# A change to a kernel

A Trainium2 kernel in raw Bass. Each change is traced through the code before it is run; then its result is given, and at the end why.

## The inputs

The reference program's inputs, by name, type and shape:

~~~text
L0_attn_hidden_states: float32 [8, 512, 256]
L0_attn_Wq: float32 [256, 384]
L0_attn_Wk: float32 [256, 384]
L0_attn_Wv: float32 [256, 384]
L0_attn_Wa: float32 [256, 6]
L0_attn_Wb: float32 [256, 6]
L0_attn_Wg: float32 [256, 384]
L0_attn_Wo: float32 [384, 256]
L0_attn_conv_q: float32 [384, 4]
L0_attn_conv_k: float32 [384, 4]
L0_attn_conv_v: float32 [384, 4]
L0_attn_rms_w: float32 [64]
L0_ffn_centroids: float32 [16, 256]
L0_ffn_gate_bias: float32 [16]
L0_ffn_wg_s: float32 [256, 256]
L0_ffn_wu_s: float32 [256, 256]
L0_ffn_wd_s: float32 [256, 256]
L0_ffn_wg: float32 [16, 256, 128]
L0_ffn_wu: float32 [16, 256, 128]
L0_ffn_wd: float32 [16, 128, 256]
L1_attn_W_K: float32 [16, 128, 256]
L1_attn_W_Q: float32 [16, 128, 256]
L1_attn_W_V: float32 [16, 128, 256]
L1_attn_W_O: float32 [256, 2048]
L1_ffn_lut: float32 [16]
L1_ffn_gate_idx: int32 [688, 256]
L1_ffn_up_idx: int32 [688, 256]
L1_ffn_down_idx: int32 [256, 688]
~~~

## The kernel

This version passes the check below. Parts that the changes do not touch are left out, as marked.

~~~python
from contextlib import ExitStack
import math
import numpy as np
import concourse.bass as bass
from concourse import mybir
ALU = mybir.AluOpType
ACT = mybir.ActivationFunctionType
F32 = mybir.dt.float32
F32R = mybir.dt.float32r
BF16 = mybir.dt.bfloat16
I32 = mybir.dt.int32
AX_X = mybir.AxisListType.X
P = 128
NB, T, D = 8, 512, 256
NT = T // P
KD = D // P
HEADS0, PAIRS = 6, 32
ROW = HEADS0 * PAIRS
TAPS = 4
EPS = 1e-5
NEXP, NSHARED = 16, 2
NE = NEXP + NSHARED
SHARED_RATIO = 0.1
NH, DH = 16, 128
NPAIR = NH // 2
QUADS = NH // 4 - 1
SCALE = 1.0 / math.sqrt(DH)
NEG = -1e10
INTER = 688
INTER_PAD = -(-INTER // P) * P
NM = INTER_PAD // P
LUTN = 16
FW = KD * INTER_PAD * 2 + NM * D
LC = FW // NB
TWO_PI = 2 * math.pi
ROUND = 1.5 * 2.0 ** 23
PI_HI = 6.28125
PI_LO = TWO_PI - PI_HI
PI_MAX = 3.1415925
RSQRT_SEED = float(0x5F3759DF)
START = 1
LN_LINKS = 14
NU = NB // 2
UT = 2 * NT
RT = 3
SPLIT_ROW = 1
NTILE = 80
EW = 3 * D
GATHER = 2
NG = NB * NH
FFN_PARTS = 8
FC = FW // FFN_PARTS
H_STATS3, H_CHAIN3, H_APPLY3, H_TURN3 = 0, 1, 2, 3
H_UNIT = 4
H_GATHER, H_MIX = 0, 5
H_STATS2, H_CHAIN2, H_APPLY2, H_TURN2 = 7, 8, 9, 10
H_DOWN = 11
H_STORE = 13
def two_layer_program(nc, x_in, w0, wab, cw, invf, rmsw, wo0, cent, gbias, wexp, iota16, tri, tileno, wpair, fidx, lut, out):
    ctx = ExitStack()
    with ctx:
        def sb(name, shape, dt=F32):
            return ctx.enter_context(nc.sbuf_tensor(name, shape, dt))
        def sem(name):
            return ctx.enter_context(nc.semaphore(name))
        xsort = nc.dram_tensor("tokens_by_expert", [NTILE * P, D], F32, kind="Internal").ap()
        ysort = nc.dram_tensor("expert_results", [NTILE * P, D], F32, kind="Internal").ap()
        x1 = nc.dram_tensor("x1_between_stages", [NB, T, D], F32, kind="Internal").ap()
        bank = [ctx.enter_context(nc.psum_tensor(f"bank{i}", [P, 512], F32)) for i in range(8)]
        ident = sb("ident", [P, P])
        ident_bf = sb("ident_bf", [P, P], BF16)
        causal = sb("causal", [P, P], BF16)
        xs = [sb(f"xs{i}", [P, NT, D]) for i in range(3)]
        xn = sb("xn", [P, NT, D])
        stats = sb("stats", [P, NT, 6])
        mv = sb("mv", [P, NT, 2])
        va = sb("va", [P, NT])
        ry = sb("ry", [P, NT])
        rt = sb("rt", [P, NT])
        luts = sb("luts", [P, LUTN])
        slots = sb("slots", [P, NB * NT, 2], I32)
        wts = sb("wts", [P, NB * NT, 2])
        expert_of = sb("expert_of", [P, 1])
        expert_row = sb("expert_row", [1, NTILE], I32)
        with ExitStack() as first_layer:
            def sa(name, shape, dt=F32):
                return first_layer.enter_context(nc.sbuf_tensor(name, shape, dt))
            with ExitStack() as raw:
                w8raw = raw.enter_context(nc.sbuf_tensor("w8raw", [P, KD, 8, ROW], F32))
            ge, go = ([sa(f"{name}{i}", [P, RT, T]) for i in range(2)] for name in ("ge", "go"))
            ve, vo, sn, cs, al, be = (sa(name, [P, RT, T]) for name in ("ve", "vo", "sn", "cs", "al", "be"))
            sq = [sa(f"sq{i}", [P, 2, T]) for i in range(2)]
            oe, oo = (sa(name, [P, 2, T]) for name in ("oe", "oo"))
            tt = sa("tt", [P, 4, T])
            ang = [sa(f"ang{i}", [P, T]) for i in range(2)]
            turns = [sa(f"turns{i}", [P, T]) for i in range(2)]
            w8 = [sa(f"w8_{part}", [P, KD, 8, ROW], F32R) for part in ("high", "low")]
            hT2 = [sa(f"hT2_{part}", [P, 2, KD, T], F32R) for part in ("high", "low")]
            xlate = [sa(f"xlate{i}", [P, NT, D]) for i in range(2)]
            xu = [[xs[0], xs[1]], [xs[2], xn], xlate]
            xn1 = [sa(f"xn1{i}", [P, NT, D]) for i in range(2)]
            xm = [sa(f"xm{i}", [P, NT, D]) for i in range(2)]
            hm = sa("hm", [P, 2, KD, T])
            act4 = tt
            sg2 = turns
            wsh = sa("wsh", [P, NSHARED, EW])
            wo_all = sa("wo_all", [P, 2, D])
            wo_rest = sa("wo_rest", [P, 2, D])
            wabs = sa("wabs", [P, KD, 2, HEADS0])
            cws = sa("cws", [P, 2, 4, TAPS])
            invfs = sa("invfs", [P, 1])
            rmsws = sa("rmsws", [P, 2])
            cents = sa("cents", [P, KD, NEXP])
            gbiass = sa("gbiass", [P, UT, NEXP])
            iotas = sa("iotas", [P, UT, NEXP])
            tilenos = sa("tilenos", [P, 1])
            half_pi = sa("half_pi", [P, 1])
            headsum = sa("headsum", [P, 4])
            zero = sa("zero", [P, D])
            before32 = sa("before32", [P, P])
            before = sa("before", [P, P], BF16)
            all_bf = sa("all_bf", [P, P], BF16)
            statsu = [sa(f"statsu{i}", [P, UT, 6]) for i in range(2)]
            mvu = [sa(f"mvu{i}", [P, UT, 2]) for i in range(2)]
            vau, rtu, ryu, nbu = ([sa(f"{name}{i}", [P, UT]) for i in range(2)] for name in ("vau", "rtu", "ryu", "nbu"))
            va48, rt48, ry48 = (sa(name, [P, NT * RT * 4]) for name in ("va48", "rt48", "ry48"))
            rexp = sa("rexp", [P, NT * RT * 4, PAIRS])
            aff, bia, r1, r2, pick, place, lower = (
                sa(name, [P, UT, NEXP]) for name in ("aff", "bia", "r1", "r2", "pick", "place", "lower"))
            picks = sa("picks", [P, UT, NEXP], BF16)
            m1 = sa("m1", [P, UT])
            two = sa("two", [P, UT, 2])
            fill = [sa(f"fill{i}", [P, NEXP]) for i in range(2)]
            ntile = [sa(f"ntile{i}", [P, NEXP]) for i in range(2)]
            need, upto, first, newest, shift, jump, one16 = (
                sa(name, [P, NEXP]) for name in ("need", "upto", "first", "newest", "shift", "jump", "one16"))
            free_tile = sa("free_tile", [P, 1])
            found = sa("found", [P, 1])
        with ExitStack() as unpacked:
            fws = unpacked.enter_context(nc.sbuf_tensor("fws", [P, FW], F32))
        fa2 = [sb(f"fa2_{part}", [P, NM, T], F32R) for part in ("high", "low")]
        with ExitStack() as experts_pass:
            def sx(name, shape, dt=F32):
                return experts_pass.enter_context(nc.sbuf_tensor(name, shape, dt))
            wres = sx("wres", [P, NEXP, EW])
            xt = [sx(f"xt{i}", [P, 2, D]) for i in range(4)]
            ey = [sx(f"ey{i}", [P, 2, D]) for i in range(4)]
            fidxs = sx("fidxs", [P, NB, LC], I32)
            fidx_bf = sx("fidx_bf", [P, NB, LC], BF16)
            equal = [sx(f"equal{i}", [P, LC], BF16) for i in range(2)]
            xT = [sx(f"xT{i}", [P, KD, P]) for i in range(2)]
            esg = [sx(f"esg{i}", [P, P]) for i in range(2)]
            eh = [sx(f"eh{i}", [P, P]) for i in range(2)]
            ehT = [sx(f"ehT{i}", [P, P]) for i in range(2)]
        def split(name, shape):
            return [sb(f"{name}_{part}", shape, F32R) for part in ("high", "low")]
        fw2 = split("fw2", [P, FW])
        h2 = [split(f"h2{i}", [P, KD, T]) for i in range(2)]
        f2 = split("f2", [P, KD, T])
        yg = sb("yg", [P, NT, 2, D])
        q2 = split("q2", [P, T])
        k2 = split("k2", [P, T])
        v2 = [split(f"v2{i}", [P, NT, 2, DH]) for i in range(2)]
        pr = sb("pr", [P, NT, T])
        p2 = split("p2", [P, 3, T])
        z2 = split("z2", [P, T])
        negmax = sb("negmax", [P, NT])
        rsum = sb("rsum", [P, NT])
        rinv = sb("rinv", [P, NT])
        fsg = [sb(f"fsg{i}", [P, T]) for i in range(2)]
        ft = [sb(f"ft{i}", [P, T]) for i in range(2)]
        wraw = [sb(f"wraw{i}", [P, 6 * D]) for i in range(2)]
        wraw_o = [sb(f"wraw_o{i}", [P, 2, D]) for i in range(2)]
        wqk2 = [split(f"wqk{i}", [P, 2, KD, DH]) for i in range(2)]
        wv2 = [split(f"wv{i}", [P, KD, 2 * DH]) for i in range(2)]
        wo2 = [split(f"wo{i}", [P, D]) for i in range(2)]
        def ffn_weights(part):
            w = fw2[part]
            return (w[:, 0:KD * INTER_PAD].rearrange("p (k n) -> p k n", k=KD),
                    w[:, KD * INTER_PAD:2 * KD * INTER_PAD].rearrange("p (k n) -> p k n", k=KD),
                    w[:, 2 * KD * INTER_PAD:].rearrange("p (m n) -> p m n", m=NM))
        s_const = sem("consts_loaded")
        s_made = sem("consts_made")
        s_made2 = sem("consts_selected")
        s_setup = sem("setup_by_vector")
        s_w8h = sem("l0_weights_high")
        s_w8l = sem("l0_weights_split")
        s_x = [sem(f"unit_loaded{i}") for i in range(3)]
        s_x1s = [sem(f"unit_stored{i}") for i in range(3)]
        s_ln1 = sem("unit_ln1_statistics")
        s_xn1 = sem("unit_ln1_normalised")
        s_t1 = sem("unit_ln1_transposed")
        s_hh = sem("unit_input_high")
        s_hl = sem("unit_input_split")
        s_pv = sem("l0_conv_products")
        s_pg = sem("l0_gate_products")
        s_ft = sem("l0_first_taps")
        s_cb = [sem(f"l0_conv{name}_done") for name in ("q", "k", "e", "o")]
        s_n1 = sem("l0_turns_biased")
        s_n = sem("l0_turns")
        s_rng = sem("l0_angle_reduced")
        s_abs = sem("l0_angle_abs")
        s_trig = sem("l0_sin_cos")
        s_gr = sem("l0_gates_read")
        s_ab = sem("l0_alpha_beta")
        s_bm = sem("l0_beta_taken")
        s_scan = sem("l0_scanned")
        s_sq = sem("l0_squares")
        s_gm = sem("l0_gate_taken")
        s_ms = sem("l0_square_sums")
        s_rr = sem("l0_rms")
        s_re = sem("l0_rms_spread")
        s_rT = sem("l0_rms_transposed")
        s_y = sem("l0_gated")
        s_o0 = sem("l0_out_product")
        s_res = sem("l0_residual")
        s_l0 = sem("l0_chain")
        s_ln2 = sem("unit_ln2_statistics")
        s_xm = sem("unit_ln2_normalised")
        s_t2 = sem("unit_ln2_transposed")
        s_hm = sem("unit_router_input")
        s_lg = sem("router_logits")
        s_lgc = sem("router_logits_clamped")
        s_ex = sem("router_exp")
        s_pk = sem("router_picks")
        s_rk = sem("router_ranks")
        s_slot = sem("router_slots")
        s_sg = sem("shared_gate_product")
        s_su = sem("shared_up_product")
        s_ss = sem("shared_silu")
        s_sp = sem("shared_activation")
        s_dn = sem("shared_down_product")
        s_acc = sem("shared_added")
        s_sc = [sem(f"tokens_scattered{i}") for i in range(2)]
        s_zero = sem("sorted_tokens_cleared")
        s_wres = sem("expert_weights_loaded")
        s_col = sem("tile_experts")
        s_rowp = sem("tile_experts_turned")
        s_row = sem("tile_experts_row")
        s_xt = [sem(f"tiles_loaded{i}") for i in range(4)]
        s_et = sem("tile_transposed")
        s_ex2 = sem("tile_copied")
        s_eg = sem("tile_gate_up")
        s_es = sem("tile_silu")
        s_ea = sem("tile_activation")
        s_eu = sem("tile_activation_transposed")
        s_ec = sem("tile_activation_copied")
        s_ed = sem("tile_down")
        s_ey = sem("tile_result")
        s_yst = [sem(f"tiles_stored{i}") for i in range(4)]
        s_yg = [sem(f"results_gathered{i}") for i in range(NT)]
        s_mix = sem("results_mixed")
        s_fidx = [sem(f"ffn_indices_loaded{i}") for i in range(2)]
        s_lut = sem("lut_added")
        s_lidx = sem("lut_index")
        s_leq = sem("lut_compared")
        s_x1 = [sem(f"x_loaded_stage2_{i}") for i in range(3)]
        s_st2 = [sem(f"out_stored{i}") for i in range(3)]
        s_xn = {n: sem(f"ln{n}_normalised") for n in (2, 3)}
        s_hTp = {n: sem(f"ln{n}_transposed") for n in (2, 3)}
        s_hTa = {n: sem(f"ln{n}_high") for n in (2, 3)}
        s_hTv = {n: sem(f"ln{n}_split") for n in (2, 3)}
        s_lnc = {n: sem(f"ln{n}_chain") for n in (2, 3)}
        s_wr = [sem(f"head_weights_loaded{i}") for i in range(2)]
        s_wro = [sem(f"out_weights_loaded{i}") for i in range(2)]
        s_wrv = [sem(f"v_weights_loaded{i}") for i in range(2)]
        s_wqh = sem("head_qk_weights_high")
        s_wvh = sem("pair_v_weights_high")
        s_wv = sem("pair_v_weights_split")
        s_woh = sem("head_out_weights_high")
        s_wq = sem("head_qk_weights_split")
        s_wo = sem("head_out_weights_split")
        s_q = sem("q_product")
        s_k = sem("k_product")
        s_v = sem("v_half_product")
        s_qh = sem("q_high")
        s_ql = sem("q_split")
        s_kh = sem("k_high")
        s_kl = sem("k_split")
        s_vh = sem("v_high")
        s_vl = sem("v_split")
        s_s = sem("scores_bank")
        s_mx = sem("score_max_bank")
        s_e = sem("exps")
        s_t = sem("probs_transposed_bank")
        s_ph = sem("probs_high_bank")
        s_pl = sem("probs_split_bank")
        s_z = sem("z_product")
        s_zh = sem("z_high")
        s_zl = sem("z_split")
        s_o = sem("out_product_bank")
        s_ob = sem("out_product_added")
        s_ri = sem("row_sum_inverted")
        s_fwh = sem("ffn_weights_high")
        s_fw = sem("ffn_weights_split")
        s_fg = sem("ffn_gate_product")
        s_fu = sem("ffn_up_product")
        s_fs = sem("ffn_silu")
        s_fm = sem("ffn_activation")
        s_fh = sem("ffn_activation_high")
        s_fa = sem("ffn_activation_split")
        s_fd = sem("ffn_down_bank")
        s_fadd = sem("ffn_down_added")
        CONST_DMAS = 15
        block = ctx.enter_context(nc.Block())
        def stored(engine):
            for i in range(4):
                engine.wait_ge(s_yst[i], 16 * NTILE // 8)
        def first_layer_over(engine):
            engine.wait_ge(s_acc, 2 * NU)
            for i in range(2):
                engine.wait_ge(s_sc[i], 16 * 2 * UT * NU // 2)
        def rows(ap):
            return ap.rearrange("(n p) d -> p n d", p=P)
        def row_parts(r):
            if r == SPLIT_ROW:
                return ((slice(0, P), 1, slice(P // 2, ROW)), (slice(0, P // 2), 0, slice(P, ROW)))
            return ((slice(0, P), r // 2, slice(0, P)),)
        GATES = ((4, 0), (5, 0), (4, 1), (5, 1), (4, 2), (5, 2), (6, 0), (7, 0), (6, 1), (7, 1), (6, 2), (7, 2))
        SCORE_BANKS = ((0, 2), (1,), (3,))
        PROB_TILES = ((0,), (1, 3), (2,))
        PROB_COLS = (4 * P, 4 * P, 2 * P)
        def score(i):
            if i == 0:
                return bank[2][:, 3 * P:4 * P]
            return bank[{2: 2, 1: 3, 3: 4}[i]][:, 0:(i + 1) * P]
        def prob_at(j):
            return ((0, 0), (1, 0), (2, 0), (1, 3 * P))[j]
        @block.sync
        def _(sp):
            for dst, src in ((w8raw[:, :, 0:6, :], w0), (wabs[:], wab), (cws[:], cw), (invfs[:], invf),
                             (rmsws[:], rmsw), (wo_all[:], wo0[0:P]), (wo_rest[0:P // 2], wo0[P:ROW]),
                             (wo_rest[P // 2:P], wo0[P:ROW]), (cents[:], cent), (gbiass[:], gbias), (iotas[:], iota16),
                             (before32[:], tri), (tilenos[:], tileno), (luts[:], lut),
                             (wsh[:], wexp[NEXP:NE].rearrange("e p n -> p e n"))):
                sp.dma_start(dst, src).then_inc(s_const, 16)
            def load_unit(u):
                if u >= 3:
                    sp.wait_ge(s_x1s[u % 3], 32 * (u // 3))
                for ab in range(2):
                    sp.dma_start(xu[u % 3][ab][:], rows(x_in[2 * u + ab, :, :])).then_inc(s_x[u % 3], 16)
            for u in range(3):
                load_unit(u)
            sp.wait_ge(s_setup, 2)
            for n in range(NTILE // 8):
                sp.dma_start(xsort[n * 8 * P:(n + 1) * 8 * P, :].rearrange("(t p) d -> p t d", p=P),
                             zero[:].unsqueeze(1).to_broadcast([P, 8, D])).then_inc(s_zero, 16)
            for u in range(NU):
                for ab in range(2):
                    sp.wait_ge(s_acc, 2 * u + ab + 1)
                    sp.dma_start(x1[2 * u + ab, :, :].rearrange("(n p) d -> p n d", p=P), xu[u % 3][ab][:]
                                 ).then_inc(s_x1s[u % 3], 16)
                if u + 3 < NU:
                    load_unit(u + 3)
                if u == NU - 2:
                    sp.wait_ge(s_gm, RT * NU)
                    sp.wait_ge(s_ms, RT * NU)
                    sp.dma_start(wres[:], wexp[0:NEXP].rearrange("e p n -> p e n")).then_inc(s_wres, 16)
            def pair_weights(p, w):
                return ((s_wr[p], wraw[p][:, 0:4 * D], w[:, 0:4 * D]),
                        (s_wrv[p], wraw[p][:, 4 * D:6 * D], w[:, 4 * D:6 * D]),
                        (s_wro[p], wraw_o[p][:].rearrange("p h d -> p (h d)"), w[:, 6 * D:]))
            def load_x(b):
                if b >= 3:
                    sp.wait_ge(s_st2[b % 3], 16 * (b // 3))
                sp.dma_start(xs[b % 3][:], rows(x1[b, :, :])).then_inc(s_x1[b % 3], 16)
            def load_indices(c):
                if c >= 2:
                    sp.wait_ge(s_lidx, c - 1)
                sp.dma_start(fidxs[:, c, :], fidx[c, :, :]).then_inc(s_fidx[c % 2], 16)
            first_layer_over(sp)
            for i in range(3):
                sp.wait_ge(s_x1s[i], 32 * len(range(i, NU, 3)))
            for n in range(NTILE // 2):
                if n >= 4:
                    sp.wait_ge(s_et, 2 * (n - 3))
                sp.dma_start(xt[n % 4][:], xsort[2 * n * P:2 * (n + 1) * P, :].rearrange("(t p) d -> p t d", p=P)
                             ).then_inc(s_xt[n % 4], 16)
                if n == 1 or n % 5 == 0 and n // 5 < NB - 1:
                    load_indices(n // 5 + 1 if n else 0)
                if n in (24, 28):
                    load_x(n // 4 - 6)
                if n in (10, 16):
                    p = n // 8 - 1
                    for loaded, dst, src in pair_weights(p, wpair[p]):
                        sp.dma_start(dst, src).then_inc(loaded, 16)
            stored(sp)
            def reload_pair(n, p, w):
                qk, v_, o = pair_weights(p, w)
                sp.wait_ge(s_wq, 2 * n - 2)
                sp.dma_start(qk[1], qk[2]).then_inc(qk[0], 16)
                sp.wait_ge(s_wv, n - 1)
                sp.dma_start(v_[1], v_[2]).then_inc(v_[0], 16)
                sp.wait_ge(s_wo, 2 * n - 2)
                sp.dma_start(o[1], o[2]).then_inc(o[0], 16)
            for n in range(2, NB * NPAIR):
                reload_pair(n, n % 2, wpair[n % NPAIR])
                if n % NPAIR == 2 and 1 <= n // NPAIR < NB - 1:
                    load_x(n // NPAIR + 1)
        @block.gpsimd
        def _(pool):
            pool.memset(ident[:], 0.0).then_inc(s_made, 1)
            pool.memset(ident_bf[:], 0.0).then_inc(s_made, 1)
            pool.memset(causal[:], 0.0).then_inc(s_made, 1)
            pool.memset(half_pi[:], math.pi / 2).then_inc(s_made, 1)
            pool.memset(headsum[:], 1.0).then_inc(s_made, 1)
            pool.wait_ge(s_made, 5)
            for m in (ident, ident_bf):
                pool.affine_select(out=m[:], in_=m[:], compare_op=ALU.not_equal, fill=1.0, base=0,
                                   pattern=[[-1, P]], channel_multiplier=1).then_inc(s_made2, 1)
            pool.affine_select(out=causal[:], in_=causal[:], compare_op=ALU.is_ge, fill=NEG, base=0,
                               pattern=[[-1, P]], channel_multiplier=1).then_inc(s_made2, 1)
            pool.affine_select(out=headsum[:], in_=headsum[:], compare_op=ALU.is_ge, fill=0.0, base=0,
                               pattern=[[-PAIRS, 4]], channel_multiplier=1).then_inc(s_made2, 1)
            pool.wait_ge(s_made2, 4)
            pool.affine_select(out=headsum[:], in_=headsum[:], compare_op=ALU.is_ge, fill=0.0, base=PAIRS - 1,
                               pattern=[[PAIRS, 4]], channel_multiplier=-1).then_inc(s_made2, 1)
            def gate_taken(u, r):
                n = RT * u + r
                pool.wait_ge(s_scan, n + 1)
                pool.wait_ge(s_gr, 12 * u + 2 * r + 2)
                for gate, scanned in ((ge, oe), (go, oo)):
                    ins = pool.tensor_tensor(gate[u % 2][:, r, :], gate[u % 2][:, r, :], scanned[:, n % 2, :], ALU.mult)
                ins.then_inc(s_gm, 1)
            def beta_taken(u, r):
                pool.wait_ge(s_trig, RT * u + r + 1)
                pool.wait_ge(s_ab, 6 * u + 2 * r + 2)
                for wave in (cs, sn):
                    ins = pool.tensor_tensor(wave[:, r, :], wave[:, r, :], be[:, r, :], ALU.mult)
                ins.then_inc(s_bm, 1)
            def scatter(u, n0, n1):
                if n0 == 0:
                    if u == 0:
                        pool.wait_ge(s_zero, 16 * NTILE // 8)
                    pool.wait_ge(s_xm, 2 * u + 2)
                    pool.wait_ge(s_slot, u + 1)
                for n in range(n0, n1):
                    i, c = divmod(n, 2)
                    pool.indirect_dma_start(
                        xsort, bass.IndirectOffsetOnAxis(ap=slots[:, u * UT + i, c:c + 1], axis=0),
                        xm[i // NT][:, i % NT, :], None).then_inc(s_sc[u % 2], 16)
            for it in range(NU + 1):
                if it >= 1:
                    for r in range(RT):
                        gate_taken(it - 1, r)
                        if it >= 2:
# ... lines 447 to 455 left out
            def low_qk_weights(g, e, r):
                high, low = (w[:].rearrange("p c k n -> p (c k n)") for w in wqk2[e])
                pool.wait_ge(s_wqh, g + 1)
                pool.tensor_tensor(low, wraw[r][:, 2 * e * D:2 * (e + 1) * D], high.bitcast(F32), ALU.subtract
                                   ).then_inc(s_wq, 1)
            def low_v_weights(n, r):
                high, low = (w[:].rearrange("p k n -> p (k n)") for w in wv2[r])
                pool.wait_ge(s_wvh, n + 1)
                pool.tensor_tensor(low, wraw[r][:, 4 * D:6 * D], high.bitcast(F32), ALU.subtract).then_inc(s_wv, 1)
            def low_out_weights(g, e, r):
                pool.wait_ge(s_woh, g + 1)
                pool.tensor_tensor(wo2[e][1][:], wraw_o[r][:, e, :], wo2[e][0][:].bitcast(F32), ALU.subtract
                                   ).then_inc(s_wo, 1)
            def low_ffn_weights(n):
                pool.wait_ge(s_fwh, n + 1)
                pool.tensor_tensor(fw2[1][:, n * FC:(n + 1) * FC], fws[:, n * FC:(n + 1) * FC],
                                   fw2[0][:, n * FC:(n + 1) * FC].bitcast(F32), ALU.subtract).then_inc(s_fw, 1)
# ... lines 473 to 504 left out
            def high(dst, src, done, scale=1.0):
                sc.activation(dst, src, ACT.Copy, scale=scale).then_inc(done, 1)
# ... lines 507 to 514 left out
            def input_high(u):
                for j in range(4):
                    sc.wait_ge(s_t1, 4 * u + j + 1)
                    high(hT2[0][:, j // KD, j % KD, :], bank[j][:], s_hh)
            def tap_angle(u, r):
                sc.wait_ge(s_pv, 12 * u + 4 * r + 1)
                sc.activation(ang[(RT * u + r) % 2][:], bank[0][:], ACT.Copy,
                              scale=cws[:, r % 2, 0, TAPS - 1:TAPS]).then_inc(s_ft, 1)
# ... lines 523 to 573 left out
            def spread_rms(u):
                sc.wait_ge(s_rr, u + 1)
                sc.activation(rexp[:], ry48[:].unsqueeze(2).to_broadcast([P, NT * RT * 4, PAIRS]), ACT.Copy
                              ).then_inc(s_re, 1)
            def router_input(u):
                for j in range(4):
                    sc.wait_ge(s_t2, 4 * u + j + 1)
                    sc.activation(hm[:, j // KD, j % KD, :], bank[(6, 7, 4, 5)[j]][:], ACT.Copy).then_inc(s_hm, 1)
            def router_exp(u):
                sc.wait_ge(s_lgc, u + 1)
                sc.activation(aff[:], bia[:], ACT.Exp, scale=-1.0).then_inc(s_ex, 1)
# ... lines 585 to 644 left out
            def tile_input(t):
                sc.wait_ge(s_et, t + 1)
                if t >= 2:
                    sc.wait_ge(s_eg, t - 1)
                sc.activation(xT[t % 2][:].rearrange("p k n -> p (k n)"), bank[t % 2][:, 0:D], ACT.Copy
                              ).then_inc(s_ex2, 1)
            def tile_silu(t):
                sc.wait_ge(s_eg, t + 1)
                if t >= 2:
                    sc.wait_ge(s_ea, t - 1)
                sc.activation(esg[t % 2][:], bank[2 + t % 2][:, 0:P], ACT.Silu).then_inc(s_es, 1)
            def tile_turned(t):
                sc.wait_ge(s_eu, t + 1)
                if t >= 2:
                    sc.wait_ge(s_ed, t - 1)
                sc.activation(ehT[t % 2][:], bank[4 + t % 2][:, 0:P], ACT.Copy).then_inc(s_ec, 1)
            def tile_result(t):
                n = t // 2
                sc.wait_ge(s_ed, t + 1)
                if t % 2 == 0 and n >= 4:
                    sc.wait_ge(s_yst[n % 4], 16 * (n // 4))
                sc.activation(ey[n % 4][:, t % 2, :], bank[6 + t % 2][:, 0:D], ACT.Copy).then_inc(s_ey, 1)
            def store_tiles(n):
                sc.wait_ge(s_ey, 2 * n + 2)
                sc.dma_start(ysort[2 * n * P:2 * (n + 1) * P, :].rearrange("(t p) d -> p t d", p=P), ey[n % 4][:]
                             ).then_inc(s_yst[n % 4], 16)
            def layer_norm_high(n, b, dst, bank0):
                sc.wait_ge(s_hTp[n], b + 1)
                for k in range(KD):
                    high(dst[0][:, k, :], bank[bank0 + k][:], s_hTa[n])
            def high_qk(g):
                sc.wait_ge(s_q, g + 1)
                high(q2[0][:], bank[0][:], s_qh, SCALE)
                sc.wait_ge(s_k, g + 1 + 2 * START)
                high(k2[0][:], bank[1][:], s_kh)
            def high_v(c, src):
                sc.wait_ge(s_v, c + 1 + 3 * START)
                high(v2[c // 2 % 2][0][:, 2 * (c % 2):2 * (c % 2) + 2].rearrange("p t h n -> p (t h n)"), src, s_vh)
            def high_qk_weights(g):
                e, r = g % 2, g // 2 % 2
                sc.wait_ge(s_wr[r], 16 * (g // 4 + 1))
                if g >= 2:
                    sc.wait_ge(s_k, g - 1 + 2 * START)
                high(wqk2[e][0][:].rearrange("p c k n -> p (c k n)"), wraw[r][:, 2 * e * D:2 * (e + 1) * D], s_wqh)
            def high_v_weights(n):
                r = n % 2
                sc.wait_ge(s_wrv[r], 16 * (n // 2 + 1))
                if n >= 2:
                    sc.wait_ge(s_v, 2 * n - 2 + 3 * START)
                high(wv2[r][0][:].rearrange("p k n -> p (k n)"), wraw[r][:, 4 * D:6 * D], s_wvh)
            def high_out_weights(g):
                e, r = g % 2, g // 2 % 2
                sc.wait_ge(s_wro[r], 16 * (g // 4 + 1))
                if g >= 2:
                    sc.wait_ge(s_o, 2 * g - 2 + 3 * START)
                high(wo2[e][0][:], wraw_o[r][:, e, :], s_woh)
            def high_ffn_weights(n):
                if n == 0:
                    sc.wait_ge(s_lut, NB * LUTN)
                high(fw2[0][:, n * FC:(n + 1) * FC], fws[:, n * FC:(n + 1) * FC], s_fwh)
# ... lines 705 to 728 left out
            def high_probs(g):
                for n in range(3):
                    sc.wait_ge(s_t, 3 * g + n + 1)
                    high(p2[0][:, n, 0:PROB_COLS[n]], bank[2 + n][:, 0:PROB_COLS[n]], s_ph)
            def high_z(g):
                sc.wait_ge(s_z, g + 1)
                high(z2[0][:], bank[0][:], s_zh)
            def silu(b, m):
                sc.wait_ge(s_fg, b * NM + m + 1)
                if b * NM + m >= 2:
                    sc.wait_ge(s_fm, b * NM + m - 1)
                sc.activation(fsg[m % 2][:], bank[6][:], ACT.Silu).then_inc(s_fs, 1)
            def high_unit(b, m):
                sc.wait_ge(s_fm, b * NM + m + 1)
                if m == 0 and b >= 1:
                    sc.wait_ge(s_fd, 2 * b)
                high(fa2[0][:, m, :], ft[m % 2][:], s_fh)
            def store_out(b):
                sc.wait_ge(s_fadd, 2 * b + 2)
                sc.dma_start(rows(out[b, :, :]), xs[b % 3][:]).then_inc(s_st2[b % 3], 16)
# ... lines 749 to 812 left out
            def link(ins):
                linked[0] += 1
                ins.then_inc(s_l0, 1)
                v.wait_ge(s_l0, linked[0])
# ... lines 817 to 823 left out
            def low(parts, src, done, at=lambda part: part[:], scale=None):
                high_ = at(parts[0]).bitcast(F32)
                if scale is None:
                    v.tensor_tensor(at(parts[1]), src, high_, ALU.subtract).then_inc(done, 1)
                else:
                    v.scalar_tensor_tensor(at(parts[1]), src, scale, high_, ALU.mult, ALU.subtract).then_inc(done, 1)
            def layer_norm_low(n, b, dst, bank0):
                for k in range(KD):
                    v.wait_ge(s_hTa[n], b * KD + k + 1)
                    low(dst, bank[bank0 + k][:], s_hTv[n], lambda part: part[:, k, :])
            def unit_stats(which, src, ab):
                for i in range(NT):
                    ins = v.bn_stats(statsu[which][:, ab * NT + i, :], src[ab][:, i, :])
                link(ins)
# ... lines 838 to 847 left out
            def first_norm(u):
                v.wait_ge(s_x[u % 3], 32 * (u // 3 + 1))
                for ab in range(2):
                    unit_stats(0, xu[u % 3], ab)
                unit_norm(0, s_ln1)
            def input_low(u):
                for j in range(4):
                    v.wait_ge(s_hh, 4 * u + j + 1)
                    low(hT2, bank[j][:], s_hl, lambda part: part[:, j // KD, j % KD, :])
            def tap(r, quant, s):
                return cws[:, r % 2, quant, TAPS - 1 - s:TAPS - s]
# ... lines 859 to 874 left out
            def conv_value(u, r):
                for j, dst in enumerate((ve, vo)):
                    v.wait_ge(s_ft, 9 * u + 3 * r + 2 + j)
                    conv_rest(dst[:, r, :], bank[2 + j], r, 2 + j, s_cb[2 + j], RT * u + r + 1)
# ... lines 879 to 902 left out
            def rms(u):
                v.wait_ge(s_ms, RT * u + RT)
                link(v.tensor_scalar(va48[:], bank[6][:, 0:NT * RT * 4], 1.0 / (2 * PAIRS), EPS, ALU.mult, ALU.add))
                rsqrt(ry48, rt48, va48, NT * RT * 4, link)
                v.sem_inc(s_rr, 1)
# ... lines 908 to 921 left out
            def flat(a):
                return a[:].rearrange("p t e -> p (t e)")
# ... lines 924 to 950 left out
                def spread(per_expert):
                    return per_expert[:].unsqueeze(1).to_broadcast([P, UT, NEXP])
# ... lines 953 to 983 left out
            def shared_product(u, n):
                v.wait_ge(s_ss, 4 * u + n + 1)
                v.wait_ge(s_su, 4 * u + n + 1)
                v.tensor_tensor(act4[:, n, :], sg2[n % 2][:], bank[5 + 2 * (n % 2)][:], ALU.mult).then_inc(s_sp, 1)
            def shared_add(u, ab):
                v.wait_ge(s_dn, 2 * u + ab + 1)
                for i in range(2):
                    x2 = xu[u % 3][ab][:, 2 * i:2 * i + 2, :].rearrange("p n d -> p (n d)")
                    ins = v.scalar_tensor_tensor(x2, bank[(4, 6)[ab] + i][:], SHARED_RATIO, x2, ALU.mult, ALU.add)
                ins.then_inc(s_acc, 1)
# ... lines 994 to 1041 left out
            def tile_product(t):
                v.wait_ge(s_es, t + 1)
                if t >= 2:
                    v.wait_ge(s_eu, t - 1)
                v.tensor_tensor(eh[t % 2][:], esg[t % 2][:], bank[2 + t % 2][:, P:2 * P], ALU.mult).then_inc(s_ea, 1)
            def unpack_index(c):
                v.wait_ge(s_fidx[c % 2], 16 * (c // 2 + 1))
                v.tensor_copy(fidx_bf[:, c, :], fidxs[:, c, :]).then_inc(s_lidx, 1)
            def unpack_equal(c, e):
                n = c * LUTN + e
                v.wait_ge(s_lidx, c + 1)
                if n >= 2:
                    v.wait_ge(s_lut, n - 1)
                v.tensor_scalar(equal[n % 2][:], fidx_bf[:, c, :], float(e), None, ALU.is_equal).then_inc(s_leq, 1)
# ... lines 1056 to 1075 left out
            def low_qk(g):
                v.wait_ge(s_qh, g + 1)
                low(q2, bank[0][:], s_ql, scale=SCALE)
                v.wait_ge(s_kh, g + 1)
                low(k2, bank[1][:], s_kl)
            def low_v(c, src):
                v.wait_ge(s_vh, c + 1)
                low(v2[c // 2 % 2], src, s_vl,
                    lambda part: part[:, 2 * (c % 2):2 * (c % 2) + 2].rearrange("p t h n -> p (t h n)"))
# ... lines 1085 to 1095 left out
                def link(ins):
                    done[0] += 1
                    ins.then_inc(s_lnc[n], 1)
                    v.wait_ge(s_lnc[n], b * LN_LINKS + done[0])
# ... lines 1100 to 1124 left out
            def low_probs(g):
                for n in range(3):
                    v.wait_ge(s_ph, 3 * g + n + 1)
                    low(p2, bank[2 + n][:, 0:PROB_COLS[n]], s_pl, lambda part: part[:, n, 0:PROB_COLS[n]])
            def low_z(g):
                v.wait_ge(s_zh, g + 1)
                low(z2, bank[0][:], s_zl)
            def invert_sums(g):
                v.wait_ge(s_ob, g + START)
                v.wait_ge(s_e, g + 1)
                v.reciprocal(rinv[:], rsum[:]).then_inc(s_ri, 1)
# ... lines 1136 to 1153 left out
            def ffn_low(b, m):
                v.wait_ge(s_fh, b * NM + m + 1)
                low(fa2, ft[m % 2][:], s_fa, lambda part: part[:, m, :])
            def ffn_add(b, n):
                v.wait_ge(s_fd, 2 * b + n + 1)
                x2 = xs[b % 3][:, 2 * n:2 * n + 2, :].rearrange("p n d -> p (n d)")
                v.tensor_tensor(x2, bank[6 + n][:], x2, ALU.add).then_inc(s_fadd, 1)
# ... lines 1161 to 1242 left out
        def _(pe):
# ... lines 1244 to 1249 left out
            def mm3(dst, w, x, start, stop):
                mm(dst, w[0], x[0], start=start, stop=False)
                mm(dst, w[0], x[1], start=False, stop=False)
                return mm(dst, w[1], x[0], start=False, stop=stop)
            def parts(pair, at):
                return [at(t) for t in pair]
            def project3(dst, w_at, x):
                for k in range(KD):
                    ins = mm3(dst, [w_at(part, k) for part in range(2)], parts(x, lambda t: t[:, k, :]),
                              k == 0, k == KD - 1)
                return ins
            def unit_turn(u, src, ready, banks, done):
                for ab in range(2):
                    pe.wait_ge(ready, 2 * u + ab + 1)
                    for k in range(KD):
                        for i in range(NT):
                            ins = pe.transpose(bank[banks[ab * KD + k]][:, i * P:(i + 1) * P],
                                               src[ab][:, i, k * P:(k + 1) * P], ident[:])
                        ins.then_inc(done, 1)
            def rows_product(dst, quant, r):
# ... lines 1270 to 1274 left out
            def conv_products(u, r, quants):
                for j in quants:
                    if RT * u + r >= 1:
                        pe.wait_ge(s_cb[j], RT * u + r)
                    rows_product(bank[j], j, r).then_inc(s_pv, 1)
# ... lines 1280 to 1297 left out
            def rms_turn(u, r):
# ... lines 1299 to 1301 left out
                for i in range(NT):
                    at = (i * RT + r) * 4
                    ins = pe.transpose(bank[(6, 7, 4)[r]][:, i * P:(i + 1) * P],
                                       rexp[:, at:at + 4, :].rearrange("p h c -> p (h c)"), ident[:])
                ins.then_inc(s_rT, 1)
            def out_product(u, ab):
                pe.wait_ge(s_y, RT * u + RT)
                if ab == 1 and u + 1 < NU:
                    pe.wait_ge(s_gr, 12 * (u + 1) + 12)
                half = slice(ab * P // 2, (ab + 1) * P // 2)
                for i in range(NT):
                    dst = bank[(6, 4)[ab] + i // 2][:, (i % 2) * D:(i % 2 + 1) * D]
                    at = slice(i * P, (i + 1) * P)
                    for par, src in enumerate((ge[u % 2], go[u % 2])):
                        mm(dst, src[:, 2 * ab, at], wo_all[:, par, :], start=(par == 0), stop=False)
                        ins = mm(dst, src[half, SPLIT_ROW, at], wo_rest[half, par, :], start=False, stop=(par == 1))
                ins.then_inc(s_o0, 1)
            def router_turn(u):
                pe.wait_ge(s_res, 2 * u + 2)
                unit_turn(u, xm, s_xm, (6, 7, 4, 5), s_t2)
            def router_logits(u):
                pe.wait_ge(s_hm, 4 * u + 4)
                for i in range(UT):
                    for k in range(KD):
                        ins = mm(bank[6][:, i * NEXP:(i + 1) * NEXP], hm[:, i // NT, k, i % NT * P:(i % NT + 1) * P],
                                 cents[:, k, :], start=(k == 0), stop=(k == KD - 1))
                ins.then_inc(s_lg, 1)
            def shared_gate_up(u, n):
                ab, e = divmod(n, NSHARED)
                b0 = 4 + 2 * (n % 2)
                if n == 1:
                    pe.wait_ge(s_lgc, u + 1)
                if n >= 2:
                    pe.wait_ge(s_sp, 4 * u + n - 1)
                for part, done in ((0, s_sg), (1, s_su)):
                    for k in range(KD):
                        at = k * D + part * P
                        ins = mm(bank[b0 + part][:], wsh[:, e, at:at + P], hm[:, ab, k, :], start=(k == 0),
                                 stop=(k == KD - 1))
                    ins.then_inc(done, 1)
            def router_ranks(u):
                if u + 1 < NU:
                    pe.wait_ge(s_cb[0], RT * (u + 1) + RT)
                pe.wait_ge(s_pk, u + 1)
                chosen = picks[:].rearrange("p t e -> p (t e)")
                mm(bank[0][:, 0:UT * NEXP], before[:], chosen, start=True, stop=False)
                for i in range(1, UT):
                    mm(bank[0][:, i * NEXP:UT * NEXP], all_bf[:], chosen[:, 0:(UT - i) * NEXP], start=False,
                       stop=(i == UT - 1))
                for i in range(UT):
                    ins = mm(bank[0][:, UT * NEXP:(UT + 1) * NEXP], all_bf[:], picks[:, i, :], start=(i == 0),
                             stop=(i == UT - 1))
                ins.then_inc(s_rk, 1)
            def shared_down(u, ab):
                pe.wait_ge(s_sp, 4 * u + 3 + ab)
                for i in range(NT):
                    for e in range(NSHARED):
                        ins = mm(bank[(4, 6)[ab] + i // 2][:, (i % 2) * D:(i % 2 + 1) * D],
                                 act4[:, 2 * ab + e, i * P:(i + 1) * P], wsh[:, e, 2 * D:3 * D], start=(e == 0),
                                 stop=(e == NSHARED - 1))
                ins.then_inc(s_dn, 1)
            def first_turn(u):
                if u >= 2:
                    pe.wait_ge(s_slot, u - 1)
                if u >= 1:
                    for j in range(4):
                        pe.wait_ge(s_cb[j], RT * u)
                unit_turn(u, xn1, s_xn1, (0, 1, 2, 3), s_t1)
            first_turn(0)
            pe.wait_ge(s_w8l, 1)
            for it in range(NU + 1):
                x, y = it - 1, it
                old, new = it >= 1, it < NU
                if new:
                    pe.wait_ge(s_hl, 4 * y + 4)
                    conv_products(y, 0, (0, 1, 2, 3))
                    gate_products(y, (0, 1, 2, 3))
                if old:
                    square_sums(x, 0)
                if new:
                    gate_products(y, (4, 5))
                if old:
                    square_sums(x, 1)
                if new:
                    gate_products(y, (6, 7, 8, 9))
                if old:
                    square_sums(x, 2)
                if new:
                    gate_products(y, (10, 11))
                    conv_products(y, 1, (0, 1, 2, 3))
                if old:
                    for r in range(RT):
                        rms_turn(x, r)
                if new:
                    conv_products(y, 2, (0, 1))
                if old:
                    out_product(x, 0)
                if new:
                    conv_products(y, 2, (2, 3))
                if old:
                    out_product(x, 1)
                    router_turn(x)
                    router_logits(x)
                    shared_gate_up(x, 0)
                    shared_gate_up(x, 1)
                    router_ranks(x)
                    shared_gate_up(x, 2)
                    shared_gate_up(x, 3)
                if it + 1 < NU:
                    first_turn(it + 1)
                if old:
                    for ab in range(2):
                        shared_down(x, ab)
            pe.wait_ge(s_col, 1)
            pe.wait_ge(s_acc, 2 * NU)
            mm(bank[7][0:1, 0:NTILE], expert_of[:], ident[:, 0:NTILE], start=True, stop=True).then_inc(s_rowp, 1)
            pe.wait_ge(s_row, 1)
            pe.wait_ge(s_wres, 16)
            def tile_turn(t):
                pe.wait_ge(s_xt[t // 2 % 4], 16 * (t // 8 + 1))
                if t >= 2:
                    pe.wait_ge(s_ex2, t - 1)
                for k in range(KD):
                    ins = pe.transpose(bank[t % 2][:, k * P:(k + 1) * P], xt[t // 2 % 4][:, t % 2, k * P:(k + 1) * P], ident[:])
                ins.then_inc(s_et, 1)
            def tile_gate_up(t, e):
                pe.wait_ge(s_ex2, t + 1)
                if t >= 2:
                    pe.wait_ge(s_ea, t - 1)
                for k in range(KD):
                    ins = mm(bank[2 + t % 2][:, 0:D], xT[t % 2][:, k, :],
                             wres[:, bass.ds(e, 1), k * D:(k + 1) * D].rearrange("p a n -> p (a n)"),
                             start=(k == 0), stop=(k == KD - 1))
                ins.then_inc(s_eg, 1)
            def tile_turn_back(t):
                pe.wait_ge(s_ea, t + 1)
                if t >= 2:
                    pe.wait_ge(s_ec, t - 1)
                pe.transpose(bank[4 + t % 2][:, 0:P], eh[t % 2][:], ident[:]).then_inc(s_eu, 1)
            def tile_down(t, e):
                pe.wait_ge(s_ec, t + 1)
                if t >= 2:
                    pe.wait_ge(s_ey, t - 1)
                mm(bank[6 + t % 2][:, 0:D], ehT[t % 2][:],
                   wres[:, bass.ds(e, 1), 2 * D:3 * D].rearrange("p a n -> p (a n)"), start=True, stop=True
                   ).then_inc(s_ed, 1)
            experts = []
            for t in range(NTILE + 3):
                if t < NTILE:
                    tile_turn(t)
                if 0 <= t - 1 < NTILE:
                    tile_gate_up(t - 1, experts[t - 1])
                if t < NTILE:
                    experts.append(pe.value_load(expert_row[0:1, t:t + 1], min_val=0, max_val=NEXP - 1))
                if 0 <= t - 2 < NTILE:
                    tile_turn_back(t - 2)
                if 0 <= t - 3 < NTILE:
                    tile_down(t - 3, experts[t - 3])
            stored(pe)
            def make_qk(g):
                e, h_ = g % 2, h2[g // NH % 2]
                pe.wait_ge(s_wq, g + 1)
                if g % NH == 0:
                    pe.wait_ge(s_hTv[2], (g // NH + 1) * KD)
                project3(bank[0][:], lambda part, k: wqk2[e][part][:, 0, k, :], h_).then_inc(s_q, 1)
                project3(bank[1][:], lambda part, k: wqk2[e][part][:, 1, k, :], h_).then_inc(s_k, 1)
            def make_v(c, dst):
                n, half = divmod(c, 2)
                h_ = h2[n // NPAIR % 2]
                pe.wait_ge(s_wv, n + 1)
                if c % NH == 0:
                    pe.wait_ge(s_hTv[2], (c // NH + 1) * KD)
                for i in range(2):
                    for k in range(KD):
                        at = (2 * half + i) * P
                        ins = mm3(dst[:, 2 * i * DH:2 * (i + 1) * DH], parts(h_, lambda t: t[:, k, at:at + P]),
                                  parts(wv2[n % 2], lambda t: t[:, k, :]), k == 0, k == KD - 1)
                ins.then_inc(s_v, 1)
            def turn(n, b):
                pe.wait_ge(s_xn[n], b + 1)
                for k in range(KD):
                    for i in range(NT):
                        ins = pe.transpose(bank[6 + k][:, i * P:(i + 1) * P], xn[:, i, k * P:(k + 1) * P], ident[:])
                ins.then_inc(s_hTp[n], 1)
            def scores(g):
                pe.wait_ge(s_ql, g + 1)
                pe.wait_ge(s_kl, g + 1)
                for tiles in SCORE_BANKS:
                    for i in tiles:
                        mm3(score(i), parts(q2, lambda t: t[:, i * P:(i + 1) * P]),
                            parts(k2, lambda t: t[:, 0:(i + 1) * P]), i == tiles[0], False)
                for tiles in SCORE_BANKS:
                    for i in tiles:
                        ins = mm(score(i)[:, i * P:(i + 1) * P], ident_bf[:], causal[:], start=False,
                                 stop=(i == tiles[-1]))
                    ins.then_inc(s_s, 1)
            def transpose_probs(g):
                pe.wait_ge(s_e, g + 1)
                for tiles in PROB_TILES:
                    for j in tiles:
                        n, c = prob_at(j)
                        for i in range(j, NT):
                            at = c + (i - j) * P
                            ins = pe.transpose(bank[2 + n][:, at:at + P], pr[:, i, j * P:(j + 1) * P], ident[:])
                    ins.then_inc(s_t, 1)
            def make_z(g):
                pe.wait_ge(s_vl, 2 * (g // 2) + 2)
                done = 0
                for n, tiles in enumerate(PROB_TILES):
                    pe.wait_ge(s_pl, 3 * g + n + 1)
                    for t_ in tiles:
                        n_, c = prob_at(t_)
                        done += 1
                        ins = mm3(bank[0][:, t_ * P:T], parts(v2[g // 2 % 2], lambda t: t[:, t_, g % 2, :]),
                                  parts(p2, lambda t: t[:, n_, c:c + T - t_ * P]), done == 1, done == NT)
                ins.then_inc(s_z, 1)
            def project_out(g):
                pe.wait_ge(s_wo, g + 1)
                pe.wait_ge(s_zl, g + 1)
                pe.wait_ge(s_ob, g + START)
                for n in range(2):
                    for i in (2 * n, 2 * n + 1):
                        ins = mm3(bank[6 + n][:, (i % 2) * D:(i % 2 + 1) * D],
                                  parts(z2, lambda t: t[:, i * P:(i + 1) * P]), parts(wo2[g % 2], lambda t: t[:]),
                                  True, True)
                    ins.then_inc(s_o, 1)
            gate, up, down = zip(ffn_weights(0), ffn_weights(1))
            def ffn_unit(b, m):
                if b == 0 and m == 0:
                    pe.wait_ge(s_fw, FFN_PARTS)
                if m == 0:
                    pe.wait_ge(s_hTv[3], (b + 1) * KD)
                project3(bank[6][:], lambda part, k: gate[part][:, k, m * P:(m + 1) * P], f2).then_inc(s_fg, 1)
                project3(bank[7][:], lambda part, k: up[part][:, k, m * P:(m + 1) * P], f2).then_inc(s_fu, 1)
            def ffn_down(b, n):
                pe.wait_ge(s_fa, (b + 1) * NM)
                for i in (2 * n, 2 * n + 1):
                    for m in range(NM):
                        ins = mm3(bank[6 + n][:, (i % 2) * D:(i % 2 + 1) * D],
                                  parts(fa2, lambda t: t[:, m, i * P:(i + 1) * P]), [w[:, m, :] for w in down],
                                  m == 0, m == NM - 1)
                ins.then_inc(s_fd, 1)
            def extra(g):
                b, h = divmod(g, NH)
                if b > 0:
                    if h == H_TURN3:
                        pe.wait_ge(s_ob, g + START)
                        turn(3, b - 1)
                    if 0 <= h - H_UNIT < NM:
                        pe.wait_ge(s_ob, g + START)
                        ffn_unit(b - 1, h - H_UNIT)
                    if 0 <= h - H_DOWN < 2:
                        pe.wait_ge(s_ob, g + START)
                        ffn_down(b - 1, h - H_DOWN)
                if b + 1 < NB and h == H_TURN2:
                    pe.wait_ge(s_ob, g + START)
                    turn(2, b + 1)
            def extra_read(g):
                b, h = divmod(g, NH)
                if b > 0:
                    if h == H_TURN3:
                        pe.wait_ge(s_hTv[3], b * KD)
                    if 0 <= h - H_UNIT < NM:
                        pe.wait_ge(s_fm, (b - 1) * NM + h - H_UNIT + 1)
                    if 0 <= h - H_DOWN < 2:
                        pe.wait_ge(s_fadd, 2 * (b - 1) + h - H_DOWN + 1)
                if b + 1 < NB and h == H_TURN2:
                    pe.wait_ge(s_hTv[2], (b + 2) * KD)
            def head(g):
                if g > 0:
                    extra_read(g - 1)
                    project_out(g - 1)
                if g + 1 < NG:
                    make_qk(g + 1)
                transpose_probs(g)
                if g + 2 < NG:
                    pe.wait_ge(s_vl, g + 2)
                    make_v(g + 2, bank[5])
                extra(g)
                if g + 1 < NG:
                    pe.wait_ge(s_ql, g + 2)
                make_z(g)
                if g + 1 < NG:
                    scores(g + 1)
            turn(2, 0)
            make_qk(0)
            make_v(0, bank[5])
            make_v(1, bank[2])
            pe.wait_ge(s_vl, 2)
            scores(0)
            for g in range(NG):
                head(g)
            last = NB - 1
            project_out(NG - 1)
            pe.wait_ge(s_ob, NG + START)
            turn(3, last)
            for m in range(NM):
                if m > 0:
                    pe.wait_ge(s_fm, last * NM + m)
                ffn_unit(last, m)
            pe.wait_ge(s_fm, last * NM + NM)
            for n in range(2):
                ffn_down(last, n)
_OUT = (NB, T, D)
def kernel(**inputs):
    import concourse.bacc as bacc
    from concourse.bass_utils import run_bass_kernel_spmd
    a = {k: np.asarray(v) for k, v in inputs.items()}
    def halves(w, parity):
        return w[..., parity::2]
    def kt(w):
        return w.reshape(KD, P, -1).transpose(1, 0, 2)
    wq, wk, wv, wg = (a["L0_attn_W" + c] for c in "qkvg")
    w0 = np.stack([halves(wq, 0), halves(wk, 0), halves(wv, 0), halves(wv, 1), halves(wg, 0), halves(wg, 1)], 1)
# ... lines 1616 to 1619 left out
    cw = np.stack([cw[..., :P], np.tile(cw[..., P:], 2)])
    cw = cw.transpose(3, 0, 1, 2)
    invf = np.tile((1.0 / 10000.0 ** (np.arange(0, 64, 2, dtype=np.float32) / np.float32(64))).astype(np.float32), 4)
    rw = np.tile(a["L0_attn_rms_w"].reshape(PAIRS, 2), (4, 1))
    wo0 = a["L0_attn_Wo"].reshape(ROW, 2, D)
    cent = kt(a["L0_ffn_centroids"].T)
    gb = np.tile(a["L0_ffn_gate_bias"], (P, UT, 1))
# ... lines 1627 to 1629 left out
    def ekt(w):
        return w.reshape(NE, KD, P, P).transpose(0, 2, 1, 3).reshape(NE, P, D)
# ... lines 1632 to 1635 left out
    iota = np.tile(np.arange(NEXP, dtype=np.float32), (P, UT, 1))
# ... lines 1637 to 1642 left out
    def padded(idx):
        return np.concatenate([idx, np.full((INTER_PAD - INTER, D), LUTN, idx.dtype)])
# ... lines 1645 to 1647 left out
    lut = np.tile(a["L1_ffn_lut"], (P, 1))
# ... lines 1649 to 1653 left out
    for name, arr in named.items():
        arr = np.ascontiguousarray(arr)
        arrays[f"in_{name}"] = arr
        args.append(nc.dram_tensor(f"in_{name}", arr.shape, mybir.dt.from_np(arr.dtype), kind="ExternalInput").ap())
    args.append(nc.dram_tensor("out_x", _OUT, F32, kind="ExternalOutput").ap())
# ... lines 1659 to 1662 left out
~~~

## The check

Each version is built for the chip and then run in the instruction-level simulator with its race detector on. The run must end, and the outputs must be finite and agree with the reference within bounds. A version can fail by a data race, a semaphore race, a deadlock, NaN or inf, wrong values, a read of memory that it has not written, or a refusal by the build. The simulator fills memory that was never written with NaN and refuses most reads of bytes that still belong to an earlier tile.

## Change 1, to the kernel above

~~~diff
--- before.py
+++ after.py
@@ -47,6 +47,7 @@
 NTILE = 80
 EW = 3 * D
 GATHER = 2
+CLOCK_TURNS = 180
 NG = NB * NH
 FFN_PARTS = 8
 FC = FW // FFN_PARTS
@@ -288,6 +289,7 @@
         s_z = sem("z_product")
         s_zh = sem("z_high")
         s_zl = sem("z_split")
+        s_clk = sem("clock_turns_done")
         s_o = sem("out_product_bank")
         s_ob = sem("out_product_added")
         s_ri = sem("row_sum_inverted")
@@ -1457,6 +1459,10 @@
                     tile_turn_back(t - 2)
                 if 0 <= t - 3 < NTILE:
                     tile_down(t - 3, experts[t - 3])
+            for i in range(CLOCK_TURNS):
+                ins = pe.transpose(bank[7][:, i % NT * P:(i % NT + 1) * P], ident[:], ident[:])
+            ins.then_inc(s_clk, 1)
+            pe.wait_ge(s_clk, 1)
             stored(pe)
             def make_qk(g):
                 e, h_ = g % 2, h2[g // NH % 2]
~~~

### Trace

1. The diff, hunk by hunk.
 - Hunk 1 adds the constant `CLOCK_TURNS = 180`.
 - Hunk 2 adds one semaphore, `s_clk`.
 - Hunk 3, on the tensor queue after the expert tile loop and before `stored(pe)`, adds 180 transposes of `ident` into `bank[7]`, columns `i % 4 * 128` onward, then one increment of `s_clk` and a wait for 1.

2. Operands. `ident` is `[P, P]` F32 in SBUF; the output slice is `[P, 128]` F32 in PSUM, and 4 × 128 = 512 columns fill exactly one 2 KiB bank. `turn` issues the same form, `pe.transpose(bank[6 + k][:, i * P:(i + 1) * P], xn[...], ident[:])`. Here the data and the identity are one tensor, both only read. `ident` is written by the pool memset and affine_select, and the tensor queue has already used it in `first_turn` and `tile_turn`. Its contents are complete.

3. Semaphore `s_clk`. It has one increment, on transpose 179, and one wait for 1 on the same queue. Matmuls complete in program order by the Trainium skill's TensorE page, so the value 1 arrives. No clear, no second producer. The hang question closes there. The number of declared semaphores: single names plus lists come to roughly 150, below the 256 the Trainium skill gives; one more is small, though the count reserved by the builder is not shown.

4. Who else uses `bank[7]` around this point? In the expert pass, `tile_down` writes `bank[6 + t % 2][:, 0:D]`; odd tiles go to bank 7. The last trips of `for t in range(NTILE + 3)`: t = 82 runs `tile_down(79)`, 79 odd, so bank 7, columns 0 to 255. It increments `s_ed` to 80.

5. The reader of that result is ScalarE: `sc.wait_ge(s_ed, t + 1)`, then `sc.activation(ey[n % 4][:, t % 2, :], bank[6 + t % 2][:, 0:D], ACT.Copy).then_inc(s_ey, 1)`. For t = 79 it starts when `s_ed` is 80 and signals `s_ey` = 80.

6. Is there a wait on the tensor queue between `tile_down(79)` and the first added transpose? In `tile_down(79)`, `pe.wait_ge(s_ey, t - 1)` waits for 78, meaning results 0 to 77 are read; that covers the previous bank 7 user, tile 77. Nothing there waits for 79 or 80. The added loop carries no wait of its own. `pe.wait_ge(s_clk, 1)` follows the transposes and concerns only the tensor engine.

7. Does `stored(pe)` cover it? `engine.wait_ge(s_yst[i], 16 * NTILE // 8)` asks for 160 on each of four semaphores, that is ten stores each, 40 pairs. `store_tiles(39)` waits `s_ey` ≥ 80, so `stored` does imply that tile 79 was read. But it stands after the added loop. In the old code this was exactly the line that kept later bank 7 writes off `tile_result(79)`; the new writes come ahead of it.

8. By hand. `tile_down(79)` finishes, `s_ed` = 80. Transpose 0 writes bank 7 columns 0 to 127, transpose 1 columns 128 to 255: the same bytes `tile_result(79)` is still to read. Transposes 2 and 3 write the other half of the bank, also the same bank and quadrants. Nothing orders transpose 0 after the read, which only begins once `s_ed` reaches 80. With 180 transposes queued back to back, the ScalarE read falls among them.

9. Could the read be ordered by some indirect path? ScalarE's `tile_result(79)` needs `s_ed` 80, which the tensor engine raises just before the loop; the tensor engine has no later wait until `s_clk`. So no chain exists from that read to any added write. Tile 78 uses bank 6, untouched by the loop.

10. Other readers of bank 7: `mm(bank[7][0:1, 0:NTILE], ...)` raised `s_rowp`, whose turned row was consumed before `pe.wait_ge(s_row, 1)`; closed. Downstream, `turn(2, 0)` and `project_out` write bank 7 later on the same in-order queue, and nothing reads the transposes' output.

11. Values. If the race were not reported, tile 79's result could become identity rows; whether tile 79 holds real tokens cannot be told from the printed lines. The race detector runs regardless of data, so the unordered write against `bank[7][:, 0:D]` comes first. Forecast: a data race between the added transposes and ScalarE's read in `tile_result(79)`.

Verdict before the run: it fails with a data race (chance of passing: 4 in 100).

### Result

The version failed with a data race.

~~~text
PsumBankConflict: PSUM bank conflict (core 0): Activation READ(bank7) and the earlier PE WRITE(bank7) both use PSUM bank 7, partitions 0-31, and nothing orders them: the earlier instruction is PE instruction #1924 and engine Activation is only synchronized with PE instructions through #1905.
Prior Instruction I-20175 :  PE Matmult out=[dt.float32@bank7_set+256:[[512, 128], [1, 128]]] in=[dt.float32@ident_set:[[128, 128], [1, 128]], dt.float32@ident_set:[[128, 128], [1, 128]]] start_tensor_calc=True stop_tensor_calc=True is_transpose=True tile_size=(128, 128) tile_position=(0, 0) 
Current Instruction I-3386 : ACT Activation wait:S[tile_down]>=80 out=[dt.float32@ey3_set+256:[[512, 128], [1, 256]]] in=[dt.float32@bank7_set:[[512, 128], [1, 256]], 0, 1, 0] func=ActivationFunctionType.Copy  update:S[tile_result]++1
~~~

## Trying a fix

Step 6 found it: the Activation read in the message, waiting for `tile_down` 80, is `tile_result(79)`, and the PE transpose of `ident` into bank 7 follows no wait for it. A repair needs a drained bank; bank 0 is, since `tile_gate_up(79)` waits for `s_ex2` 80.

~~~diff
--- before.py
+++ after.py
@@ -1461,5 +1461,5 @@
                     tile_down(t - 3, experts[t - 3])
             for i in range(CLOCK_TURNS):
-                ins = pe.transpose(bank[7][:, i % NT * P:(i % NT + 1) * P], ident[:], ident[:])
+                ins = pe.transpose(bank[0][:, i % NT * P:(i % NT + 1) * P], ident[:], ident[:])
             ins.then_inc(s_clk, 1)
             pe.wait_ge(s_clk, 1)
~~~

Bank 0 last holds the transposes of tile 78, read by `tile_input(78)`. The tensor queue has waited for that read before the loop. The next user, `make_qk(0)`, writes from the same queue after the wait on `s_clk` and starts a fresh sum. No semaphore count or space changes. The remaining risk is a left-out reader of bank 0 around the turn of the layers, which is unlikely. Chance of passing: 94 in 100.

The patched version passed the check.

The pass confirms that bank 0 was free of pending reads at the loop, also in the left-out lines, which the forecast could only call unlikely to hold a reader. The patched version was not run on a chip. The patch cures the fault and adds no wait: all 180 transposes still precede `stored(pe)`. A wait for `s_ey` at `NTILE` before the loop would also order the writes and keep bank 7; that was not run.

## Why change 1 failed

The Trainium skill's PSUM page gives the rule: a TensorE write and a ScalarE read must not access one bank and quadrant at the same time, whichever columns they touch; the chip raises an error and the reader mostly gets wrong data. Before the change, `stored(pe)` stood ahead of the next bank 7 writes. A run on a chip would likely go wrong too (none was made).

The trace in hindsight. Steps 6 and 7 decided it: the wait for 78 does not reach tile 79, and `stored(pe)` comes too late. Two steps rest partly on left-out lines: step 2 on when `ident` is complete, since no printed tensor wait on `s_made2` appears, and step 10 on the consumer of the `s_rowp` row. The failing run settles neither directly; the patched version passes with the same `ident` operands, which supports step 2, but it no longer puts the transposes in bank 7 and so says nothing new of step 10. The gap from #1905 to #1924 is 19, so if #1905 is `tile_down(79)` the writer is transpose 18, whose 18 % 4 = 2 gives the printed +256. That lies outside the columns read, so the report is about the bank; step 8 had counted transposes 2 and 3 for the same reason.

To carry over. When filler TensorE work is put after a loop that drains through rotating PSUM banks, check that an earlier wait on the same queue covers the last reader of the chosen bank, counting every column of the bank in the quadrants written and not only the columns written.
